# A change to a kernel

A Trainium2 kernel in Tile for eight cores. Each change is traced through the code before it is run; then its result is given, and at the end why.

## The inputs

The reference program's inputs, by name, type and shape, before any split over the cores:

~~~text
x: bfloat16 [16, 256, 32, 32]
L0_conv_gamma: bfloat16 [256]
L0_conv_beta: bfloat16 [256]
L0_conv_w_qkv: bfloat16 [768, 256]
L0_conv_b_qkv: bfloat16 [768]
L0_conv_w_proj: bfloat16 [256, 256]
L0_conv_b_proj: bfloat16 [256]
L1_conv_w1: bfloat16 [1, 2, 3, 3]
L1_conv_b1: bfloat16 [1]
L1_conv_w2: bfloat16 [1, 1, 3, 3]
L1_conv_b2: bfloat16 [1]
L2_conv_gn_w: bfloat16 [256]
L2_conv_gn_b: bfloat16 [256]
L2_conv_wq: bfloat16 [256, 256]
L2_conv_bq: bfloat16 [256]
L2_conv_wk: bfloat16 [256, 256]
L2_conv_bk: bfloat16 [256]
L2_conv_wv: bfloat16 [256, 256]
L2_conv_bv: bfloat16 [256]
L2_conv_wp: bfloat16 [256, 256]
L2_conv_bp: bfloat16 [256]
L3_conv_Wq: bfloat16 [32, 256]
L3_conv_bq: bfloat16 [32]
L3_conv_Wk: bfloat16 [32, 256]
L3_conv_bk: bfloat16 [32]
L3_conv_Wv: bfloat16 [256, 256]
L3_conv_bv: bfloat16 [256]
L3_conv_gamma: bfloat16 [1]
~~~

## The kernel

This version passes the check below. Lines that stand in the diff are not repeated here, as marked.

~~~python
# ... lines 1 to 6 stand in the diff
ALU = mybir.AluOpType
AF = mybir.ActivationFunctionType
AX = mybir.AxisListType
EPS = 1e-5
def input_shard_spec():
    return {"x": (("core_a", "core_b", "hbm"), None, None, None)}
# ... lines 13 to 198 stand in the diff
            g.memset(v[:, :, 256:257], 1.0)
# ... lines 200 to 205 stand in the diff
        return v
    def group_norm(self, x, lay, pool):
        nc = self.nc
        mv = pool.tile([128, 2, 2], F32, tag="mv")
        for k in range(2):
            st = pool.tile([128, 2, 6], F32, tag="bnst", bufs=4)
# ... lines 212 to 228 stand in the diff
        nc.vector.tensor_mul(s[:], va[:], self.gam[lay][:])
        nc.vector.tensor_mul(t[:], gs[:, :, 0], s[:])
        nc.vector.tensor_sub(t[:], self.bet[lay][:], t[:])
        h = pool.tile([128, 2, 1024], BF, tag="h")
# ... lines 233 to 249 stand in the diff
            pv = self.psg.tile([128, 512], F32, tag="G")
            for i in range(2):
                m = 2 * mp + i
                ps = self.pss.tile([128, 1024], F32, tag="S")
                for k in range(2):
                    w = h[:, k, 128 * m:128 * m + 128]
                    for nh in range(2):
# ... lines 257 to 273 stand in the diff
        for m in range(8):
            nc.tensor.matmul(u[:, 0:257], lhsT=P[:, m, 128 * n:128 * n + 128], rhs=V[:, m, 0:257],
# ... lines 276 to 294 stand in the diff
        for n in range(8):
            r = self.rec[:, b, 0, n:n + 1]
# ... lines 297 to 378 stand in the diff
                m = 2 * mp + i
                for k in range(2):
# ... lines 381 to 422 stand in the diff
    with (
        tc.sbuf_pool(name="cst", bufs=1) as cst,
        tc.sbuf_pool(name="stg", bufs=1) as stg,
        tc.sbuf_pool(name="work", bufs=2) as pool,
        tc.tile_pool(name="dr", bufs=1, space=MemoryType.DRAM) as dr,
        tc.psum_pool(name="pss", bufs=2) as pss,
# ... lines 429 to 451 stand in the diff
~~~

## The check

Each version is built for the chip and then run in the instruction-level simulator with its race detector on. The run must end, and the outputs must be finite and agree with the reference within bounds. A version can fail by a data race, a semaphore race, a deadlock, NaN or inf, wrong values, a read of memory that it has not written, or a refusal by the build. The simulator fills memory that was never written with NaN and refuses most reads of bytes that still belong to an earlier tile. Tile gives a tile its slot at its first write; tiles of one tag take their slots in the order in which the code first writes them, while other ready work may be reordered; a deadlock over slots is found when the kernel is built.

## Change 1, to the kernel above

~~~diff
--- before.py
+++ after.py
@@ -1,6 +1,7 @@
 import numpy as np
 from concourse import mybir
 from concourse.bass import MemoryType
+from concourse.libnrt import PhysicalAddress, get_dma_mask_from_physical, logical_to_physical_core_id
 from concourse.masks import make_identity
 BF = mybir.dt.bfloat16
 F32 = mybir.dt.float32
@@ -13,186 +14,85 @@
 class Kern:
     def __init__(self, tc, ins, outs):
         self.tc, self.nc, self.ins, self.out = tc, tc.nc, ins, outs[0]
-    def setup(self, cst, stg, psg):
+    def load(self, cst):
         nc, ins = self.nc, self.ins
-        self.psg = psg
         g = nc.gpsimd
-        self.xs = []
-        for b in range(2):
-            self.xs.append(cst.tile([128, 2, 1024], BF, name=f"x{b}"))
+        self.xs = [cst.tile([128, 2, 1024], BF, name=f"x{b}") for b in range(2)]
         xin = ins["x"]
         def xload(b, k, eng):
             eng.dma_start(out=self.xs[b][:, k], in_=xin[b, 128 * k:128 * (k + 1)].rearrange("p h w -> p (h w)"))
-        xload(0, 0, nc.sync)
-        xload(0, 1, nc.scalar)
         def wload(name, n, eng):
             t = cst.tile([128, n, 256], BF, name="w_" + name)
             eng.dma_start(out=t[:], in_=ins[name].rearrange("(a p) c -> p a c", p=128))
             return t
-        wqkv = wload("L0_conv_w_qkv", 6, nc.sync)
-        wproj = wload("L0_conv_w_proj", 2, nc.scalar)
-        xload(1, 0, nc.sync)
-        xload(1, 1, nc.scalar)
-        wq2 = wload("L2_conv_wq", 2, nc.sync)
-        wk2 = wload("L2_conv_wk", 2, nc.sync)
-        wv2 = wload("L2_conv_wv", 2, nc.sync)
-        wp2 = wload("L2_conv_wp", 2, nc.scalar)
-        wv3 = wload("L3_conv_Wv", 2, nc.scalar)
-        wqk3 = cst.tile([32, 2, 256], BF, name="wqk3")
-        nc.scalar.dma_start(out=wqk3[:, 0], in_=ins["L3_conv_Wq"][:, :])
-        nc.scalar.dma_start(out=wqk3[:, 1], in_=ins["L3_conv_Wk"][:, :])
-        idf = cst.tile([128, 128], F32, name="idf")
-        make_identity(nc, idf[:])
-        ident = cst.tile([128, 128], BF, name="ident")
-        g.tensor_copy(ident[:], idf[:])
-        self.ident = ident
-        gm = cst.tile([128, 128], F32, name="gm")
-        g.memset(gm[:], 0.0)
-        for b in range(4):
-            g.memset(gm[32 * b:32 * b + 32, 32 * b:32 * b + 32], 1.0 / 32)
-        self.gm = gm
-        mhalf = cst.tile([128, 2], F32, name="mhalf")
-        g.memset(mhalf[:], -0.5)
-        self.mhalf = mhalf
-        ones1 = cst.tile([1, 128], BF, name="ones1")
-        g.memset(ones1[:], 1.0)
-        def col(name, n=2, src=None):
+        def col(name, eng, n=2):
             t = cst.tile([128, n], BF, name="c_" + name)
-            s = ins[name] if src is None else src
-            g.dma_start(out=t[:], in_=s.rearrange("(k p) -> p k", p=128))
+            eng.dma_start(out=t[:], in_=ins[name].rearrange("(k p) -> p k", p=128))
             return t
-        def colf(t, n=2):
-            f = cst.tile([128, n], F32, name=t.name + "_f")
-            g.tensor_copy(f[:], t[:])
-            return f
-        gam0 = col("L0_conv_gamma")
-        bet0 = col("L0_conv_beta")
-        bqkv = col("L0_conv_b_qkv", 6)
-        gam2 = col("L2_conv_gn_w")
-        bet2 = col("L2_conv_gn_b")
-        bq2 = col("L2_conv_bq")
-        bv2 = col("L2_conv_bv")
-        bp2 = col("L2_conv_bp")
-        bv3 = col("L3_conv_bv")
+        SP, ACT = nc.sync, nc.scalar
+        xload(0, 0, SP)
+        xload(0, 1, ACT)
+        self.wqkv = wload("L0_conv_w_qkv", 6, SP)
+        self.wproj = wload("L0_conv_w_proj", 2, ACT)
+        gam0 = col("L0_conv_gamma", SP)
+        bet0 = col("L0_conv_beta", ACT)
+        self.bqkv = col("L0_conv_b_qkv", SP, 6)
         rows = cst.tile([1, 32], BF, name="rows")
-        g.dma_start(out=rows[:, 0:18], in_=ins["L1_conv_w1"].rearrange("a b c d -> a (b c d)"))
-        g.dma_start(out=rows[:, 18:27], in_=ins["L1_conv_w2"].rearrange("a b c d -> a (b c d)"))
+        SP.dma_start(out=rows[:, 0:18], in_=ins["L1_conv_w1"].rearrange("a b c d -> a (b c d)"))
+        SP.dma_start(out=rows[:, 18:27], in_=ins["L1_conv_w2"].rearrange("a b c d -> a (b c d)"))
         g.dma_start(out=rows[:, 27:28], in_=ins["L1_conv_b1"].rearrange("(a b) -> a b", a=1))
         g.dma_start(out=rows[:, 28:29], in_=ins["L1_conv_b2"].rearrange("(a b) -> a b", a=1))
         g.dma_start(out=rows[:, 29:30], in_=ins["L3_conv_gamma"].rearrange("(a b) -> a b", a=1))
-        bprow = cst.tile([1, 256], BF, name="bprow")
-        g.dma_start(out=bprow[:], in_=ins["L0_conv_b_proj"].rearrange("(a b) -> a b", a=1))
-        bqk3 = cst.tile([128, 2], BF, name="bqk3")
-        for i in range(4):
-            g.dma_start(out=bqk3[32 * i:32 * i + 32, 0:1], in_=ins["L3_conv_bq"].rearrange("(p a) -> p a", a=1))
-            g.dma_start(out=bqk3[32 * i:32 * i + 32, 1:2], in_=ins["L3_conv_bk"].rearrange("(p a) -> p a", a=1))
-        self.gam = {0: colf(gam0), 2: colf(gam2)}
-        self.bet = {0: colf(bet0), 2: colf(bet2)}
-        self.bqk3 = colf(bqk3)
-        def fold_a(wq, wk, name):
-            t = cst.tile([128, 2, 256], BF, name=name)
-            ps = psg.tile([128, 512], F32, tag="G")
-            for k in range(2):
-                for o in range(2):
-                    nc.tensor.matmul(ps[:, 256 * k:256 * k + 256], lhsT=wq[:, o, 128 * k:128 * k + 128],
-                                     rhs=wk[:, o, :], start=(o == 0), stop=(o == 1))
-            nc.vector.tensor_copy(t[:].rearrange("p a c -> p (a c)"), ps[:])
-            return t
-        def fold_tb(wk, bq, name):
-            t = cst.tile([128, 2], F32, name=name)
-            ps = psg.tile([128, 512], F32, tag="G")
-            for j in range(2):
-                for o in range(2):
-                    nc.tensor.matmul(ps[:, j:j + 1], lhsT=wk[:, o, 128 * j:128 * j + 128], rhs=bq[:, o:o + 1],
-                                     start=(o == 0), stop=(o == 1))
-            nc.vector.tensor_copy(t[:], ps[:, 0:2])
-            return t
-        def transpose_w(w, name):
-            t = cst.tile([128, 2, 256], BF, name=name)
-            ps = psg.tile([128, 2, 256], BF, tag="G")
-            for a in range(2):
-                for b in range(2):
-                    nc.tensor.transpose(ps[:, b, 128 * a:128 * a + 128], w[:, a, 128 * b:128 * b + 128], ident[:])
-            nc.vector.tensor_copy(t[:], ps[:])
-            return t
-        def fold_b(wv, wpT, name):
-            t = cst.tile([128, 2, 256], BF, name=name)
-            ps = psg.tile([128, 512], F32, tag="G")
-            for c in range(2):
-                for v in range(2):
-                    nc.tensor.matmul(ps[:, 256 * c:256 * c + 256], lhsT=wv[:, v, 128 * c:128 * c + 128],
-                                     rhs=wpT[:, v, :], start=(v == 0), stop=(v == 1))
-            nc.vector.tensor_copy(t[:].rearrange("p a c -> p (a c)"), ps[:])
-            return t
-        self.A, self.tb, self.Bm = {}, {}, {}
-        self.A[0] = fold_a(wqkv[:, 0:2], wqkv[:, 2:4], "A0")
-        self.tb[0] = fold_tb(wqkv[:, 2:4], bqkv[:, 0:2], "tb0")
-        wpT0 = transpose_w(wproj, "wpT0")
-        self.Bm[0] = fold_b(wqkv[:, 4:6], wpT0, "Bm0")
-        bvb = stg.tile([128, 2, 128], BF, name="bvb")
-        for v in range(2):
-            g.tensor_copy(bvb[:, v], bqkv[:, 4 + v:5 + v].to_broadcast([128, 128]))
-        ps = psg.tile([128, 512], F32, tag="G")
-        for v in range(2):
-            nc.tensor.matmul(ps[:, 0:256], lhsT=bvb[:, v], rhs=wpT0[:, v], start=(v == 0), stop=False)
-        nc.tensor.matmul(ps[:, 0:256], lhsT=ones1[:], rhs=bprow[:], start=False, stop=True)
-        self.vb0 = cst.tile([128, 2, 256], F32, name="vb0")
-        for i in range(2):
-            nc.vector.tensor_copy(self.vb0[:, i], ps[:, 0:256])
-        ps = psg.tile([128, 512], F32, tag="G")
-        nc.tensor.matmul(ps[:, 0:30], lhsT=ones1[:], rhs=rows[:, 0:30], start=True, stop=True)
-        sc = cst.tile([128, 32], F32, name="sc")
-        nc.vector.tensor_copy(sc[:, 0:30], ps[:, 0:30])
-        self.b1, self.gam3 = sc[:, 27:28], sc[:, 29:30]
-        nb2 = cst.tile([128, 1], F32, name="nb2")
-        nc.vector.tensor_scalar(nb2[:], sc[:, 28:29], -1.0, None, ALU.mult)
-        self.nb2 = nb2
+        self.rows = rows
+        self.bprow = cst.tile([1, 256], BF, name="bprow")
+        g.dma_start(out=self.bprow[:], in_=ins["L0_conv_b_proj"].rearrange("(a b) -> a b", a=1))
+        xload(1, 0, SP)
+        xload(1, 1, ACT)
+        self.wq2 = wload("L2_conv_wq", 2, SP)
+        self.wk2 = wload("L2_conv_wk", 2, SP)
+        self.wv2 = wload("L2_conv_wv", 2, SP)
+        self.wp2 = wload("L2_conv_wp", 2, SP)
+        self.wv3 = wload("L3_conv_Wv", 2, SP)
+        self.wqk3 = cst.tile([32, 2, 256], BF, name="wqk3")
+        SP.dma_start(out=self.wqk3[:, 0], in_=ins["L3_conv_Wq"][:, :])
+        SP.dma_start(out=self.wqk3[:, 1], in_=ins["L3_conv_Wk"][:, :])
+        gam2 = col("L2_conv_gn_w", SP)
+        bet2 = col("L2_conv_gn_b", SP)
+        self.bq2 = col("L2_conv_bq", SP)
+        self.bv2 = col("L2_conv_bv", SP)
+        self.bp2 = col("L2_conv_bp", SP)
+        self.bv3 = col("L3_conv_bv", SP)
+        self.bqk = cst.tile([32, 2], BF, name="bqk")
+        SP.dma_start(out=self.bqk[:, 0:1], in_=ins["L3_conv_bq"].rearrange("(p a) -> p a", a=1))
+        SP.dma_start(out=self.bqk[:, 1:2], in_=ins["L3_conv_bk"].rearrange("(p a) -> p a", a=1))
+        self.gam = {0: gam0, 2: gam2}
+        self.bet = {0: bet0, 2: bet2}
+    def consts(self, cst, stg):
+        nc = self.nc
+        g = nc.gpsimd
+        self.cst, self.stg = cst, stg
+        idf = stg.tile([128, 128], F32, name="idf")
+        make_identity(nc, idf[:])
+        self.ident = cst.tile([128, 128], BF, name="ident")
+        nc.vector.tensor_copy(self.ident[:], idf[:])
+        self.gm = cst.tile([128, 128], F32, name="gm")
+        nc.vector.memset(self.gm[:], 0.0)
+        for b in range(4):
+            nc.vector.memset(self.gm[32 * b:32 * b + 32, 32 * b:32 * b + 32], 1.0 / 32)
+        self.mhalf = cst.tile([128, 2], F32, name="mhalf")
+        g.memset(self.mhalf[:], -0.5)
+        self.ones1 = cst.tile([1, 128], BF, name="ones1")
+        nc.vector.memset(self.ones1[:], 1.0)
         ew = 450
-        e = stg.tile([128, 3, ew + 30], BF, name="e")
-        g.memset(e[:], 0.0)
+        e = stg.tile([128, 3, 480], BF, name="e")
+        nc.vector.memset(e[:], 0.0)
         for d in range(3):
             g.affine_select(out=e[:, d, 0:ew], in_=e[:, d, 0:ew], compare_op=ALU.not_equal, fill=1.0, base=161,
                             pattern=[[-1, ew]], channel_multiplier=1)
         ev = e[:].rearrange("p d (a b) -> p d a b", b=32)
         g.memset(ev[:, 0, :, 0:1], 0.0)
         g.memset(ev[:, 2, :, 1:2], 0.0)
-        self.kt = []
-        for ch in range(3):
-            ps = psg.tile([128, 512], F32, tag="G")
-            n = 0
-            for dh in (-1, 0, 1):
-                for dw in (-1, 0, 1):
-                    wi = 9 * ch + 3 * (dh + 1) + dw + 1
-                    si = stg.tile([128, 128], BF, tag="si", bufs=4)
-                    g.tensor_scalar(si[:], ident[:], sc[:, wi:wi + 1], None, ALU.mult)
-                    st = 33 + 32 * dh + dw
-                    nc.tensor.matmul(ps[:, 0:384], lhsT=si[:], rhs=e[:, dw + 1, st:st + 384], start=(n == 0), stop=(n == 8))
-                    n += 1
-            kt = cst.tile([128, 3, 128], BF, name=f"kt{ch}")
-            nc.vector.tensor_scalar(kt[:].rearrange("p a c -> p (a c)"), ps[:, 0:384],
-                                    1.0 / 256 if ch == 0 else 1.0, None, ALU.mult)
-            self.kt.append(kt)
-        self.A[2] = fold_a(wq2, wk2, "A2")
-        self.tb[2] = fold_tb(wk2, bq2, "tb2")
-        wpT2 = transpose_w(wp2, "wpT2")
-        self.Bm[2] = fold_b(wv2, wpT2, "Bm2")
-        ps = psg.tile([128, 512], F32, tag="G")
-        for j in range(2):
-            for v in range(2):
-                nc.tensor.matmul(ps[:, j:j + 1], lhsT=wpT2[:, v, 128 * j:128 * j + 128], rhs=bv2[:, v:v + 1],
-                                 start=(v == 0), stop=(v == 1))
-        self.pb2 = cst.tile([128, 2], F32, name="pb2")
-        nc.vector.tensor_add(self.pb2[:], ps[:, 0:2], bp2[:])
-        self.wvT3 = transpose_w(wv3, "wvT3")
-        self.wqkT = cst.tile([128, 2, 2, 4, 32], BF, name="wqkT")
-        ps = psg.tile([128, 2, 2, 32], BF, tag="G")
-        for i in range(2):
-            for k in range(2):
-                nc.tensor.transpose(ps[:, i, k, :], wqk3[:, i, 128 * k:128 * k + 128], ident[0:32, 0:32])
-        for c in range(4):
-            nc.vector.tensor_copy(self.wqkT[:, :, :, c, :], ps[:])
-        self.gbv3 = cst.tile([128, 2], F32, name="gbv3")
-        nc.vector.tensor_scalar(self.gbv3[:], bv3[:], self.gam3, None, ALU.mult)
+        self.e = e
         self.vs = []
         for i in range(3):
             v = cst.tile([128, 8, 258], BF, name=f"v{i}")
@@ -200,6 +100,115 @@
             self.vs.append(v)
         self.nv = 0
         self.rec = cst.tile([128, 2, 3, 8], F32, name="rec")
+        self.A, self.tb, self.Bm = {}, {}, {}
+    def fold_a(self, wq, wk, name):
+        nc = self.nc
+        t = self.cst.tile([128, 2, 256], BF, name=name)
+        ps = self.psg.tile([128, 512], F32, tag="G")
+        for k in range(2):
+            for o in range(2):
+                nc.tensor.matmul(ps[:, 256 * k:256 * k + 256], lhsT=wq[:, o, 128 * k:128 * k + 128],
+                                 rhs=wk[:, o, :], start=(o == 0), stop=(o == 1))
+        nc.scalar.activation(t[:].rearrange("p a c -> p (a c)"), ps[:], AF.Copy)
+        return t
+    def fold_cols(self, w, vec, name, add=None):
+        nc = self.nc
+        t = self.cst.tile([128, 2], F32, name=name)
+        ps = self.psg.tile([128, 512], F32, tag="G")
+        for j in range(2):
+            for o in range(2):
+                nc.tensor.matmul(ps[:, j:j + 1], lhsT=w[:, o, 128 * j:128 * j + 128], rhs=vec[:, o:o + 1],
+                                 start=(o == 0), stop=(o == 1))
+        if add is None:
+            nc.vector.tensor_copy(t[:], ps[:, 0:2])
+        else:
+            nc.vector.tensor_add(t[:], ps[:, 0:2], add[:])
+        return t
+    def transpose_w(self, w, name):
+        nc = self.nc
+        t = self.cst.tile([128, 2, 256], BF, name=name)
+        ps = self.psg.tile([128, 2, 256], BF, tag="G")
+        for a in range(2):
+            for b in range(2):
+                nc.tensor.transpose(ps[:, b, 128 * a:128 * a + 128], w[:, a, 128 * b:128 * b + 128], self.ident[:])
+        nc.scalar.activation(t[:], ps[:], AF.Copy)
+        return t
+    def fold_b(self, wv, wpT, name):
+        return self.fold_a(wv, wpT, name)
+    def setup0(self):
+        nc = self.nc
+        wqkv, bqkv = self.wqkv, self.bqkv
+        self.A[0] = self.fold_a(wqkv[:, 0:2], wqkv[:, 2:4], "A0")
+        self.tb[0] = self.fold_cols(wqkv[:, 2:4], bqkv[:, 0:2], "tb0")
+        self.wpT0 = self.transpose_w(self.wproj, "wpT0")
+        self.Bm[0] = self.fold_b(wqkv[:, 4:6], self.wpT0, "Bm0")
+        bvb = self.stg.tile([128, 2, 128], BF, name="bvb")
+        for v in range(2):
+            nc.vector.tensor_copy(bvb[:, v], bqkv[:, 4 + v:5 + v].to_broadcast([128, 128]))
+        ps = self.psg.tile([128, 512], F32, tag="G")
+        for v in range(2):
+            nc.tensor.matmul(ps[:, 0:256], lhsT=bvb[:, v], rhs=self.wpT0[:, v], start=(v == 0), stop=False)
+        nc.tensor.matmul(ps[:, 0:256], lhsT=self.ones1[:], rhs=self.bprow[:], start=False, stop=True)
+        self.vb0 = self.cst.tile([128, 2, 256], F32, name="vb0")
+        for i in range(2):
+            nc.scalar.activation(self.vb0[:, i], ps[:, 0:256], AF.Copy)
+    def setup1(self):
+        nc, cst = self.nc, self.cst
+        ps = self.psg.tile([128, 512], F32, tag="G")
+        nc.tensor.matmul(ps[:, 0:30], lhsT=self.ones1[:], rhs=self.rows[:, 0:30], start=True, stop=True)
+        sc = cst.tile([128, 32], F32, name="sc")
+        nc.vector.tensor_copy(sc[:, 0:30], ps[:, 0:30])
+        self.b1, self.gam3 = sc[:, 27:28], sc[:, 29:30]
+        self.nb2 = cst.tile([128, 1], F32, name="nb2")
+        nc.vector.tensor_scalar(self.nb2[:], sc[:, 28:29], -1.0, None, ALU.mult)
+        self.kt = []
+        for ch in range(3):
+            ps = self.psg.tile([128, 512], F32, tag="G")
+            si = self.stg.tile([128, 9, 128], BF, tag="si", bufs=2)
+            for t in range(9):
+                dh, dw = t // 3 - 1, t % 3 - 1
+                wi = 9 * ch + t
+                if t % 3 != 2:
+                    nc.scalar.activation(si[:, t], self.ident[:], AF.Copy, scale=sc[:, wi:wi + 1])
+                else:
+                    nc.vector.tensor_scalar(si[:, t], self.ident[:], sc[:, wi:wi + 1], None, ALU.mult)
+            for t in range(9):
+                dh, dw = t // 3 - 1, t % 3 - 1
+                st = 33 + 32 * dh + dw
+                nc.tensor.matmul(ps[:, 0:384], lhsT=si[:, t], rhs=self.e[:, dw + 1, st:st + 384], start=(t == 0), stop=(t == 8))
+            kt = cst.tile([128, 3, 128], BF, name=f"kt{ch}")
+            nc.scalar.activation(kt[:].rearrange("p a c -> p (a c)"), ps[:, 0:384], AF.Copy,
+                                 scale=1.0 / 256 if ch == 0 else 1.0)
+            self.kt.append(kt)
+    def setup2(self):
+        self.A[2] = self.fold_a(self.wq2, self.wk2, "A2")
+        yield 0.5
+        self.tb[2] = self.fold_cols(self.wk2, self.bq2, "tb2")
+        wpT2 = self.transpose_w(self.wp2, "wpT2")
+        yield 0.4
+        self.Bm[2] = self.fold_b(self.wv2, wpT2, "Bm2")
+        self.pb2 = self.fold_cols(wpT2, self.bv2, "pb2", add=self.bp2)
+        yield 0.6
+    def setup3(self):
+        nc, cst = self.nc, self.cst
+        self.wvT3 = self.transpose_w(self.wv3, "wvT3")
+        self.wqkT = cst.tile([128, 2, 2, 4, 32], BF, name="wqkT")
+        ps = self.psg.tile([128, 2, 2, 32], BF, tag="G")
+        for i in range(2):
+            for k in range(2):
+                nc.tensor.transpose(ps[:, i, k, :], self.wqk3[:, i, 128 * k:128 * k + 128], self.ident[0:32, 0:32])
+        for c in range(4):
+            nc.vector.tensor_copy(self.wqkT[:, :, :, c, :], ps[:])
+        rep = self.stg.tile([32, 4, 32], BF, name="rep")
+        for c in range(4):
+            nc.vector.tensor_copy(rep[:, c], self.ident[0:32, 0:32])
+        ps = self.psg.tile([128, 512], F32, tag="G")
+        nc.tensor.matmul(ps[:, 0:2], lhsT=rep[:].rearrange("p a b -> p (a b)"), rhs=self.bqk[:], start=True, stop=True)
+        self.bqk3 = cst.tile([128, 2], F32, name="bqk3")
+        nc.vector.tensor_copy(self.bqk3[:], ps[:, 0:2])
+        self.gbv3 = cst.tile([128, 2], F32, name="gbv3")
+        nc.vector.tensor_scalar(self.gbv3[:], self.bv3[:], self.gam3, None, ALU.mult)
+        yield 0.5
     def next_v(self):
         v = self.vs[self.nv % 3]
         self.nv += 1
@@ -212,17 +221,14 @@
             for c in range(2):
                 nc.vector.bn_stats(st[:, c], x[:, k, 512 * c:512 * c + 512])
             nc.vector.bn_aggr(mv[:, k], st[:].rearrange("p a b -> p (a b)"))
-        m2 = pool.tile([128, 2], F32, tag="m2")
-        nc.vector.tensor_mul(m2[:], mv[:, :, 0], mv[:, :, 0])
-        nc.vector.tensor_add(mv[:, :, 1], mv[:, :, 1], m2[:])
+            nc.vector.scalar_tensor_tensor(mv[:, k, 1:2], mv[:, k, 0:1], mv[:, k, 0:1], mv[:, k, 1:2], ALU.mult, ALU.add)
         ps = self.psg.tile([128, 512], F32, tag="G")
         nc.tensor.matmul(ps[:, 0:4], lhsT=self.gm[:], rhs=mv[:].rearrange("p a b -> p (a b)"), start=True, stop=True)
         gs = pool.tile([128, 2, 2], F32, tag="gs")
         nc.vector.tensor_copy(gs[:].rearrange("p a b -> p (a b)"), ps[:, 0:4])
         va = pool.tile([128, 2], F32, tag="va")
         nc.vector.tensor_mul(va[:], gs[:, :, 0], gs[:, :, 0])
-        nc.vector.tensor_sub(va[:], gs[:, :, 1], va[:])
-        nc.vector.tensor_scalar(va[:], va[:], EPS, None, ALU.add)
+        nc.vector.scalar_tensor_tensor(va[:], gs[:, :, 1], EPS, va[:], ALU.add, ALU.subtract)
         nc.gpsimd.tensor_tensor(va[:], va[:], self.mhalf[:], ALU.pow)
         s = pool.tile([128, 2], F32, tag="s")
         t = pool.tile([128, 2], F32, tag="t")
@@ -233,17 +239,21 @@
         for k in range(2):
             nc.vector.tensor_scalar(h[:, k], x[:, k], s[:, k:k + 1], t[:, k:k + 1], ALU.mult, ALU.add)
         return h
-    def attn_scores(self, h, lay, pool):
+    def attn_scores(self, h, lay, pool, res, between=None):
         nc = self.nc
         A, Bm = self.A[lay], self.Bm[lay]
         T = pool.tile([128, 2, 1024], BF, tag="T")
-        for j in range(2):
-            for nh in range(2):
+        for nh in range(2):
+            for j in range(2):
                 ps = self.psg.tile([128, 512], F32, tag="G")
                 for k in range(2):
                     nc.tensor.matmul(ps[:], lhsT=A[:, k, 128 * j:128 * j + 128], rhs=h[:, k, 512 * nh:512 * nh + 512],
                                      start=(k == 0), stop=(k == 1))
-                nc.scalar.activation(T[:, j, 512 * nh:512 * nh + 512], ps[:], AF.Identity, bias=self.tb[lay][:, j:j + 1])
+                if j == 0:
+                    nc.scalar.activation(T[:, j, 512 * nh:512 * nh + 512], ps[:], AF.Identity, bias=self.tb[lay][:, j:j + 1])
+                else:
+                    nc.vector.tensor_scalar(T[:, j, 512 * nh:512 * nh + 512], ps[:], self.tb[lay][:, j:j + 1], None, ALU.add)
+                yield 0.43
         P = pool.tile([128, 8, 1024], BF, tag="P")
         V = self.next_v()
         for mp in range(4):
@@ -257,17 +267,19 @@
                         nc.tensor.matmul(ps[:, 512 * nh:512 * nh + 512], lhsT=w, rhs=T[:, k, 512 * nh:512 * nh + 512],
                                          start=(k == 0), stop=(k == 1))
                 nc.scalar.activation(P[:, m], ps[:], AF.Exp, scale=1.0 / 16)
-            for i in range(2):
-                m = 2 * mp + i
                 for k in range(2):
                     nc.tensor.matmul(pv[:, 256 * i:256 * i + 256], lhsT=h[:, k, 128 * m:128 * m + 128], rhs=Bm[:, k],
                                      start=(k == 0), stop=(k == 1))
-            dst = V[:, 2 * mp:2 * mp + 2, 0:256]
-            if lay == 0:
-                nc.vector.tensor_add(dst, pv[:].rearrange("p (a c) -> p a c", a=2), self.vb0[:])
-            else:
-                nc.vector.tensor_copy(dst, pv[:].rearrange("p (a c) -> p a c", a=2))
-        return P, V
+                if between is not None:
+                    between(m)
+                if i == 1:
+                    dst = V[:, 2 * mp:2 * mp + 2, 0:256]
+                    if lay == 0:
+                        nc.vector.tensor_add(dst, pv[:].rearrange("p (a c) -> p a c", a=2), self.vb0[:])
+                    else:
+                        nc.vector.tensor_copy(dst, pv[:].rearrange("p (a c) -> p a c", a=2))
+                yield 1.1
+        res += [P, V]
     def pv(self, P, V, n, r):
         nc = self.nc
         u = self.psu.tile([128, 512], F32, tag="U")
@@ -276,19 +288,29 @@
                              start=(m == 0), stop=(m == 7))
         nc.vector.reciprocal(r, u[:, 256:257])
         return u
-    def layer0(self, b, pool):
+    def layer0(self, b, pool, res):
         nc = self.nc
         x = self.xs[b]
-        xT = pool.tile([128, 8, 256], BF, tag="xT")
-        for q in range(2):
-            ps = self.psg.tile([128, 4, 256], BF, tag="G")
-            for i in range(4):
-                for k in range(2):
-                    n = 4 * q + i
-                    nc.tensor.transpose(ps[:, i, 128 * k:128 * k + 128], x[:, k, 128 * n:128 * n + 128], self.ident[:])
-            nc.vector.tensor_copy(xT[:, 4 * q:4 * q + 4], ps[:])
         h = self.group_norm(x, 0, pool)
-        P, V = self.attn_scores(h, 0, pool)
+        if b == 0:
+            self.setup0()
+        yield 3.0
+        xT = pool.tile([128, 8, 256], BF, tag="xT", bufs=1)
+        hold = []
+        def xt(m):
+            if m % 4 == 0:
+                t = self.psg.tile([128, 4, 256], BF, tag="G", name="xtps")
+                hold[:] = [t]
+            for k in range(2):
+                nc.tensor.transpose(hold[0][:, m % 4, 128 * k:128 * k + 128], x[:, k, 128 * m:128 * m + 128], self.ident[:])
+            if m % 4 == 3:
+                nc.vector.tensor_copy(xT[:, m - 3:m + 1], hold[0][:])
+        att = []
+        yield from self.attn_scores(h, 0, pool, att)
+        P, V = att
+        for m in range(8):
+            xt(m)
+        yield 0.9
         y = pool.tile([128, 8, 256], BF, tag="y")
         ys = pool.tile([128, 8], F32, tag="ys")
         ym = pool.tile([128, 8], F32, tag="ym")
@@ -297,82 +319,113 @@
             u = self.pv(P, V, n, r)
             nc.vector.scalar_tensor_tensor(y[:, n], u[:, 0:256], r, xT[:, n], ALU.mult, ALU.add,
                                            accum_out=ys[:, n:n + 1])
-            if n % 4 == 3:
-                nc.vector.tensor_reduce(ym[:, n - 3:n + 1], y[:, n - 3:n + 1], AX.X, ALU.max)
-        return y, ys, ym
+            if n % 2 == 1:
+                nc.vector.tensor_reduce(ym[:, n - 1:n + 1], y[:, n - 1:n + 1], AX.X, ALU.max)
+            yield 0.87
+        res += [y, ys, ym]
     def conv(self, ps, src, kt, start, stop):
         nc = self.nc
         for t in range(3):
             nc.tensor.matmul(ps, lhsT=kt[:, t], rhs=src[:, 2 - t:10 - t], start=(start and t == 0), stop=(stop and t == 2))
-    def layer1(self, b, y, ys, ym, pool):
+    def layer1(self, b, y, ys, ym, pool, res):
         nc = self.nc
         cin = pool.tile([128, 3, 10], BF, tag="cin")
         nc.gpsimd.memset(cin[:], 0.0)
         nc.vector.tensor_copy(cin[:, 0, 1:9], ys[:])
         nc.vector.tensor_copy(cin[:, 1, 1:9], ym[:])
+        w12 = pool.tile([128, 8], F32, tag="w12")
+        nc.vector.scalar_tensor_tensor(w12[:], ys[:], 1.0 / 256, ym[:], ALU.mult, ALU.add)
+        yield 2.0
         ps = self.psg.tile([128, 512], F32, tag="G")
         self.conv(ps[:, 0:8], cin[:, 0], self.kt[0], True, False)
         self.conv(ps[:, 0:8], cin[:, 1], self.kt[1], False, True)
         w3 = pool.tile([128, 8], F32, tag="w3")
         nc.vector.tensor_scalar(w3[:], ps[:, 0:8], self.b1, 0.0, ALU.add, ALU.max)
-        w12 = pool.tile([128, 8], F32, tag="w12")
-        nc.vector.scalar_tensor_tensor(w12[:], ys[:], 1.0 / 256, ym[:], ALU.mult, ALU.add)
         nc.vector.tensor_add(cin[:, 2, 1:9], w12[:], w3[:])
+        yield 1.5
         ps = self.psg.tile([128, 512], F32, tag="G")
         self.conv(ps[:, 0:8], cin[:, 2], self.kt[2], True, True)
         w = pool.tile([128, 8], F32, tag="w")
         nc.scalar.activation(w[:], ps[:, 0:8], AF.Exp, scale=-1.0, bias=self.nb2[:])
         nc.vector.tensor_scalar(w[:], w[:], 1.0, None, ALU.add)
         nc.vector.reciprocal(w[:], w[:])
-        dg = pool.tile([128, 8, 128], BF, tag="dg")
+        dg = pool.tile([128, 8, 128], BF, tag="dg", bufs=1)
         for n in range(8):
             nc.vector.tensor_scalar(dg[:, n], self.ident[:], w[:, n:n + 1], None, ALU.mult)
+        yield 2.5
         z = pool.tile([128, 2, 1024], BF, tag="z")
-        for q in range(2):
-            for k in range(2):
+        for k in range(2):
+            for q in range(2):
                 ps = self.psg.tile([128, 512], F32, tag="G")
                 for i in range(4):
                     n = 4 * q + i
                     nc.tensor.matmul(ps[:, 128 * i:128 * i + 128], lhsT=y[:, n, 128 * k:128 * k + 128], rhs=dg[:, n],
                                      start=True, stop=True)
                 nc.scalar.activation(z[:, k, 512 * q:512 * q + 512], ps[:], AF.Copy)
-        return z
+                yield 0.3
+        res.append(z)
     def back(self, ub, q, k):
         ps = self.psg.tile([128, 512], BF, tag="G")
         for i in range(4):
             self.nc.tensor.transpose(ps[:, 128 * i:128 * i + 128], ub[:, 4 * q + i, 128 * k:128 * k + 128], self.ident[:])
         return ps
-    def layer2(self, b, z, pool):
+    def layer2(self, b, z, pool, res):
         nc = self.nc
         h = self.group_norm(z, 2, pool)
-        P, V = self.attn_scores(h, 2, pool)
-        ub = pool.tile([128, 8, 256], BF, tag="ub")
+        yield 4.5
+        att = []
+        yield from self.attn_scores(h, 2, pool, att)
+        P, V = att
+        ub = pool.tile([128, 8, 256], BF, tag="ub", bufs=1)
         z3 = pool.tile([128, 2, 1024], BF, tag="z3")
         for q in range(2):
             for i in range(4):
                 n = 4 * q + i
                 r = self.rec[:, b, 1, n:n + 1]
                 u = self.pv(P, V, n, r)
-                nc.vector.tensor_scalar(ub[:, n], u[:, 0:256], r, None, ALU.mult)
+                nc.scalar.activation(ub[:, n], u[:, 0:256], AF.Copy, scale=r)
+                yield 0.87
+            if q == 1:
+                yield 0.8
             for k in range(2):
                 ps = self.back(ub, q, k)
                 nc.vector.scalar_tensor_tensor(z3[:, k, 512 * q:512 * q + 512], ps[:], self.pb2[:, k:k + 1],
                                                z[:, k, 512 * q:512 * q + 512], ALU.add, ALU.add)
-        return z3
-    def layer3(self, b, z3, pool, o):
-        nc = self.nc
-        qk = []
-        for i in range(2):
-            t = pool.tile([128, 1024], BF, tag=f"qk{i}")
-            for nh in range(2):
+                yield 0.3
+        res.append(z3)
+    def layer3(self, b, z3, pool, o, done):
+        nc = self.nc
+        qk = [pool.tile([128, 1024], BF, tag=f"qk{i}", bufs=1, name=f"qk{i}") for i in range(2)]
+        yield 0.5
+        for nh in range(2):
+            for i in (1, 0):
                 ps = self.psg.tile([128, 512], F32, tag="G")
                 for k in range(2):
                     nc.tensor.matmul(ps[:], lhsT=self.wqkT[:, i, k].rearrange("p a d -> p (a d)"),
                                      rhs=z3[:, k, 512 * nh:512 * nh + 512], start=(k == 0), stop=(k == 1))
-                nc.vector.tensor_scalar(t[:, 512 * nh:512 * nh + 512], ps[:], self.bqk3[:, i:i + 1], None, ALU.add)
-            qk.append(t)
+                if i == 0:
+                    nc.vector.tensor_scalar(qk[i][:, 512 * nh:512 * nh + 512], ps[:], self.bqk3[:, i:i + 1], None, ALU.add)
+                else:
+                    nc.scalar.activation(qk[i][:, 512 * nh:512 * nh + 512], ps[:], AF.Identity, bias=self.bqk3[:, i:i + 1])
+                yield 0.43
         q4, k4 = qk
         V = self.next_v()
+        P = pool.tile([128, 8, 1024], BF, tag="P")
+        ub = pool.tile([128, 8, 256], BF, tag="ub", bufs=1)
+        w = 1024 // len(o)
+        qpo = 4 // len(o)
+        def scores(qt):
+            for g in range(2):
+                ps = self.pss.tile([128, 4, 256], F32, tag="S")
+                for i in (0, 2, 1, 3):
+                    m = 4 * g + i
+                    rg = 32 * (2 * (g % 2) + i // 2)
+                    nc.tensor.matmul(ps[:, i], lhsT=k4[rg:rg + 32, 128 * m:128 * m + 128],
+                                     rhs=q4[rg:rg + 32, 256 * qt:256 * qt + 256], start=True, stop=True)
+                dst = P[:, 4 * g:4 * g + 4, 256 * qt:256 * qt + 256]
+                nc.scalar.activation(dst, ps[:], AF.Exp, scale=float(32 ** -0.5))
+                nc.vector.tensor_scalar(dst, dst, float(np.exp(-10.0)), float(np.exp(10.0)), ALU.max, ALU.min)
+        scores(0)
         for mp in range(4):
             pv = self.psg.tile([128, 512], F32, tag="G")
             for i in range(2):
@@ -381,42 +434,59 @@
                     nc.tensor.matmul(pv[:, 256 * i:256 * i + 256], lhsT=z3[:, k, 128 * m:128 * m + 128], rhs=self.wvT3[:, k],
                                      start=(k == 0), stop=(k == 1))
             nc.vector.tensor_copy(V[:, 2 * mp:2 * mp + 2, 0:256], pv[:].rearrange("p (a c) -> p a c", a=2))
-        P = pool.tile([128, 8, 1024], BF, tag="P")
-        ub = pool.tile([128, 8, 256], BF, tag="ub")
-        for nh in range(2):
-            for mp in range(4):
-                ps = self.pss.tile([128, 2, 512], F32, tag="S")
-                for i in range(2):
-                    m = 2 * mp + i
-                    rg = 32 * (m % 4)
-                    nc.tensor.matmul(ps[:, i], lhsT=k4[rg:rg + 32, 128 * m:128 * m + 128],
-                                     rhs=q4[rg:rg + 32, 512 * nh:512 * nh + 512], start=True, stop=True)
-                dst = P[:, 2 * mp:2 * mp + 2, 512 * nh:512 * nh + 512]
-                nc.scalar.activation(dst, ps[:], AF.Exp, scale=float(32 ** -0.5))
-                nc.vector.tensor_scalar(dst, dst, float(np.exp(-10.0)), float(np.exp(10.0)), ALU.max, ALU.min)
-            for i in range(4):
-                n = 4 * nh + i
+            yield 0.43
+        for qt in range(4):
+            if qt < 3:
+                scores(qt + 1)
+                yield 0.5
+            for i in range(2):
+                n = 2 * qt + i
                 r = self.rec[:, b, 2, n:n + 1]
                 u = self.pv(P, V, n, r)
                 rg = pool.tile([128, 1], F32, tag="rg", bufs=4)
                 nc.vector.tensor_scalar(rg[:], r, self.gam3, None, ALU.mult)
-                nc.vector.tensor_scalar(ub[:, n], u[:, 0:256], rg[:], None, ALU.mult)
+                nc.scalar.activation(ub[:, n], u[:, 0:256], AF.Copy, scale=rg[:])
+                yield 0.87
+            ps = self.psg.tile([128, 2, 256], BF, tag="G")
             for k in range(2):
-                ps = self.back(ub, nh, k)
-                nc.vector.scalar_tensor_tensor(o[nh][:, k], ps[:], self.gbv3[:, k:k + 1],
-                                               z3[:, k, 512 * nh:512 * nh + 512], ALU.add, ALU.add)
-    def gather(self, cc, b, nh, o, every, sem):
-        nc = self.nc
-        cc.remote_dma_broadcast_einops(every[:], o[:].rearrange("p a c -> p (a c)"), remote_sem=sem,
-                                        repeat="R p f -> S R p f" if b == 0 else "R p f -> S p R f")
-    def store(self, cc, b, nh, every, sem):
-        nc = self.nc
-        cc.wait_inc(sem, 16, acquire=[every[:]])
-        for k in range(2):
-            for r in range(8):
-                dst = self.out[2 * r + b, 128 * k:128 * k + 128].rearrange("p h w -> p (h w)")[:, 512 * nh:512 * nh + 512]
-                src = every[r, :, 512 * k:512 * k + 512] if b == 0 else every[:, r, 512 * k:512 * k + 512]
-                nc.sync.dma_start(out=dst, in_=src)
+                for i in range(2):
+                    n = 2 * qt + i
+                    nc.tensor.transpose(ps[:, k, 128 * i:128 * i + 128], ub[:, n, 128 * k:128 * k + 128], self.ident[:])
+            for k in range(2):
+                oi, of = qt // qpo, 256 * (qt % qpo)
+                nc.vector.scalar_tensor_tensor(o[oi][:, k, of:of + 256], ps[:, k], self.gbv3[:, k:k + 1],
+                                               z3[:, k, 256 * qt:256 * qt + 256], ALU.add, ALU.add)
+            if (qt + 1) % qpo == 0:
+                done(qt // qpo)
+            yield 0.3
+    def gather(self, cc, b, i, o, recv, sem):
+        nc, tc = self.nc, self.tc
+        w = o[i].shape[-1]
+        def dst(r):
+            return self.out[2 * r + b].rearrange("(k p) h w -> p k (h w)", p=128)[:, :, w * i:w * i + w]
+        for arm in tc.SwitchCoreId([mybir.EngineType.Pool, mybir.EngineType.SP], n=128):
+            rank = arm.logical % 8
+            root = logical_to_physical_core_id(arm.logical - rank, arm.node_id_4, trn_type="TRN2")
+            pa = PhysicalAddress.from_phys(root)
+            if rank:
+                mask = get_dma_mask_from_physical(arm.pa.phys, root)
+                cc.remote_dma(recv[rank - 1], o[i][:], remote_sem=sem, pid=pa.pnc, routing_id=pa.rid, dma_engine_mask=mask)
+                continue
+            senders = [logical_to_physical_core_id(arm.logical + r, arm.node_id_4, trn_type="TRN2") for r in range(1, 8)]
+            total = sum(get_dma_mask_from_physical(p, root).bit_count() for p in senders)
+            cc.wait_entry_barrier(synchronizes=[recv[0]])
+            cc.wait_inc(sem, total, acquire=recv)
+            nc.sync.dma_start(out=dst(0), in_=o[i][:])
+            for r in range(1, 8):
+                nc.sync.dma_start(out=dst(r), in_=recv[r - 1])
+def interleave(gens):
+    live = [[c, g] for c, g in gens]
+    while live:
+        live.sort(key=lambda e: e[0])
+        try:
+            live[0][0] += next(live[0][1])
+        except StopIteration:
+            live.pop(0)
 def kernel(tc, ins, outs):
     nc = tc.nc
     kn = Kern(tc, ins, outs)
@@ -429,23 +499,34 @@
         tc.psum_pool(name="psu", bufs=2) as psu,
         tc.psum_pool(name="psg", bufs=2) as psg,
     ):
-        kn.pss, kn.psu = pss, psu
-        kn.setup(cst, stg, psg)
-        every = [[dr.tile([8, 128, 1024], BF, name=f"every0{nh}") for nh in range(2)],
-                 [cst.tile([128, 8, 1024], BF, name=f"every1{nh}") for nh in range(2)]]
-        o = [[cst.tile([128, 2, 512], BF, name=f"o{b}{nh}") for nh in range(2)] for b in range(2)]
-        y, z, z3 = {}, {}, {}
+        kn.pss, kn.psu, kn.psg = pss, psu, psg
+        kn.load(cst)
+        kn.consts(cst, stg)
+        slices = [2, 4]
+        o, recv = [], []
         for b in range(2):
-            y[b] = kn.layer0(b, pool)
-        for b in range(2):
-            z[b] = kn.layer1(b, *y[b], pool)
-            z3[b] = kn.layer2(b, z[b], pool)
-        with tc.collective(replica_groups=[list(range(8))], shared_outs=[every[b][nh][:] for b in range(2) for nh in range(2)],
-                           sems=4) as cc:
-            for b in range(2):
-                kn.layer3(b, z3[b], pool, o[b])
-                for nh in range(2):
-                    kn.gather(cc, b, nh, o[b][nh], every[b][nh], cc.sems[2 * b + nh])
-            for b in range(2):
-                for nh in range(2):
-                    kn.store(cc, b, nh, every[b][nh], cc.sems[2 * b + nh])
+            w = 1024 // slices[b]
+            o.append([cst.tile([128, 2, w], BF, name=f"o{b}{i}") for i in range(slices[b])])
+            if b == 0:
+                tiles = [dr.tile([7, 128, 2, w], BF, name=f"recv{b}{i}") for i in range(slices[b])]
+                recv.append([[t[r] for r in range(7)] for t in tiles])
+            else:
+                tiles = [cst.tile([128, 7, 2, w], BF, name=f"recv{b}{i}") for i in range(slices[b])]
+                recv.append([[t[:, r] for r in range(7)] for t in tiles])
+            kn.recv_tiles = getattr(kn, "recv_tiles", []) + [t[:] for t in tiles]
+        with tc.collective(replica_groups=[list(range(8))], shared_outs=kn.recv_tiles, sems=sum(slices)) as cc:
+            def image(b):
+                r0, r1, r2 = [], [], []
+                yield from kn.layer0(b, pool, r0)
+                if b == 0:
+                    kn.setup1()
+                yield from kn.layer1(b, *r0, pool, r1)
+                if b == 0:
+                    yield from kn.setup2()
+                yield from kn.layer2(b, r1[0], pool, r2)
+                if b == 0:
+                    yield from kn.setup3()
+                def done(i):
+                    kn.gather(cc, b, i, o[b], recv[b][i], cc.sems[sum(slices[:b]) + i])
+                yield from kn.layer3(b, r2[0], pool, o[b], done)
+            interleave([(0.0, image(0)), (13.0, image(1))])
~~~

### Trace

1. The hunks, in order.
 - Imports: `PhysicalAddress` and core-id helpers for the new `gather`.
 - `setup` becomes `load`, `consts`, `fold_*`, `setup0`..`setup3`. Tag "G" in `psg`, tag "si" now `[128, 9, 128]` with `bufs=2`; `gam`, `bet` stay bf16.
 - `group_norm`: two pairs of vector operations fused.
 - `attn_scores`: a generator, j and nh exchanged, T drained by two engines.
 - `layer0`: `xT` with `bufs=1`, transposes after the scores. `layer1`: `dg` with `bufs=1`, z loops exchanged.
 - `layer2`: `ub` with `bufs=1`. `layer3`: `qk0`, `qk1`, `ub` with `bufs=1`, scores in quarters.
 - `gather`: sends to rank 0, `recv` tiles, semaphores by slice. `interleave`: merges two generators by clock.
 - `kernel`: slices `[2, 4]`, two images at 0.0 and 13.0.

2. Setup names. `psg` and `psu` are set on `kn` before `load`. `self.wqkv`, `bqkv`, `wproj`, `rows`, `bprow`, `wq2`, `wk2`, `wv2`, `wp2`, `wv3`, `wqk3`, `bqk`, `bv3` are all loaded in `load`. `sc[:, 0:30]` is written in `setup1` before `self.gam3` is read in `setup3`. `self.e` gets its memset over all 480 columns; the last read is `st + 384` = 66 + 384 = 450. Does image 1 reach `self.A[0]` or `self.kt` before they exist? It starts at 13.0, after `setup0` at 0.0, and enters layer 1 near 34, after `setup1` near 21. Every name exists when read.

3. `group_norm`. mean·mean + var gives E[x²] in `mv[:, k, 1:2]`; (E[x²] + EPS) − mean² equals the former pair. The arithmetic holds.

4. Layer 3 PSUM. `ps` is `[128, 4, 256]` F32, two banks: i = 0, 1 in the first, i = 2, 3 in the second. For g = 0, `rg` is 0, 0, 32, 32; for g = 1 it is 64, 64, 96, 96. Do two row tiles write one bank? The Trainium skill's PSUM page says different row tiles writing one bank at once collide; here each bank has a single row tile. Pools S, U and G take 4 + 2 + 2 = 8 banks, so PSUM fits.

5. Clocks of `interleave`: the image with the lower clock runs to its next yield. Image 0: layer 0 yields 3.0, 4 × 0.43, 8 × 1.1, 0.9, 8 × 0.87, ending at 21.38. Layer 1 adds 2.0 + 1.5 + 2.5 + 4 × 0.3, giving 28.58. `setup2` adds 1.5, giving 30.08. Layer 2 adds 4.5 + 1.72 + 8.8, so its first `self.pv` comes at 45.10; it ends after 8 × 0.87, 4 × 0.3 and 0.8, at 54.06. `setup3` gives 54.56. Layer 3: 0.5 and 1.72 give 56.78, four 0.43 give 58.50, the qt = 0 `yield 0.5` gives 59.00.
 Image 1: starts at 13.0, layer 0 ends at 34.38, layer 1 at 41.58, layer 2 reaches its first `self.pv` at 41.58 + 4.5 + 1.72 + 8.8 = 56.60.

6. Tag "P", two slots. First writes up to image 0 layer 3: image 0 layer 0 (4.72), image 1 layer 0 (17.72), image 0 layer 2 (36.30), image 1 layer 2 (47.80), image 0 layer 3 (56.78). Each newcomer's slot was last read before: 20.51, 33.51, and near 52 for the fifth. Nothing waits on later code.
 `self.vs`, three buffers taken in turn: the fourth taker (image 1 layer 2) reuses that of image 0 layer 0, long read. No live V is overwritten.

7. Tag "ub", one slot, in both `layer2` and `layer3`. Image 0 layer 2 uses it from 45.10 to about 53.76. Image 1 layer 2 writes it first at 56.60, by `nc.scalar.activation(ub[:, n], u[:, 0:256], AF.Copy, scale=r)`, and last reads it in `self.back(ub, q, k)` at 65.26. Image 0 layer 3 writes its own first at 59.00, by the same form with `scale=rg[:]`. So two lives of a one-slot tag overlap in the code: 56.60 to 65.26 and 59.00 to about 67.9. The second must wait for all accesses to the first. Is that only a delay, given that other ready work may be reordered?

8. That depends on what image 1 needs to finish. Its `u` comes from `self.psu.tile([128, 512], F32, tag="U")`, `bufs=2`, shared with image 0. First writes of "U" in code order:
 - image 1 n = 0, 1, 2 at 56.60, 57.47, 58.34;
 - image 0 n = 0 at 59.00;
 - image 1 n = 3 at 59.21;
 - image 0 n = 1 at 59.87;
 - image 1 n = 4 at 60.68, its q = 1 starting after 4 × 0.87 + 2 × 0.3;
 - image 0 n = 2 at 61.54.
 Image 0 n = 0 gets a slot once image 1 n = 1 or 2 is drained. Its last reader is the activation into image 0's `ub`, which has no slot, so this "U" slot is held. Image 1 n = 3 uses the other one and drains into image 1's own `ub`. Image 0 n = 1 comes next in the tag's order, takes that slot, and its reader waits for the same `ub`. Both "U" slots are now held.

9. Can image 1 n = 4 go ahead? It needs a "U" slot, and tiles of one tag are first written in code order, so it cannot precede image 0 n = 1. Image 1's `ub` is released only after the q = 1 transposes of n = 4..7. The cycle: image 0 `ub` waits for image 1 `ub`, that waits for image 1 n = 4, that waits for a "U" slot, that waits for image 0 `ub`. No reordering of other work opens it, since the cycle has only slots and true dependencies. The 2.4 gap between 56.60 and 59.00 makes the order clear of rounding.

10. Remaining places. `recv` tiles for image 1 take 4 × 7 × 2 × 256 × 2 = 28,672 bytes a partition against 32,768 for the former `every1` tiles. `gather` on rank 0 waits for `total`, the sum of the senders' mask bits, on a semaphore per slice; how the helper counts lies outside the printed lines. `xT` lives 13.52 to 20.51 and 26.52 to 33.51, without overlap. `dg` lives 24.88 to 28.28 and 37.88 to 41.28, also apart.

11. Weighing. The "ub" and "U" cycle is certain on every schedule, because it follows from code order alone, and slot cycles are found when the kernel is built, before any value or semaphore matters. Nothing found in steps 2 to 6 or 10 comes earlier. The forecast is a deadlock over slots at the build.

Verdict before the run: it deadlocks (chance of passing: 4 in 100).

### Result

The version deadlocked.

~~~text
concourse.bass_interp.DeadlockException: Deadlock detected!
Tile ub_1353 (needed by I-1440, InstActivation from kernel.py::448) is waiting for a slot of tag 'ub' (without tag= or offset=, a tile's tag is its name) of pool 'work' (bufs=1); all of that tag's slots are held by ub_1339.
Tile u_1477 (needed by I-1478, InstMatmult from kernel.py::287) is waiting for a slot of tag 'U' of pool 'psu' (bufs=2); all of that tag's slots are held by u_1428, u_1452.
If the tiles on a line above must be live at the same time, raise bufs= for their tag or give some of them another tag.
Core 0, ins I-1479, InstMatmult from kernel.py::287 deadlocked waiting for instruction I-1478, InstMatmult from kernel.py::287 to start in instruction I-1479
Core 0, ins I-1480, InstMatmult from kernel.py::287 deadlocked waiting for instruction I-1479, InstMatmult from kernel.py::287 to start in instruction I-1480
Core 0, ins I-1486, InstReciprocal from kernel.py::289 deadlocked waiting for instruction I-1485, InstMatmult from kernel.py::287 to complete in instruction I-1486
Core 0, ins I-1487, InstActivation from kernel.py::386 deadlocked waiting for instruction I-1485, InstMatmult from kernel.py::287 to complete in instruction I-1487
Core 0, ins I-1487, InstActivation from kernel.py::386 deadlocked waiting for instruction I-1486, InstReciprocal fro
~~~

## Trying a fix

Steps 7 to 9 found this fault. `ub_1353` is image 0's layer 3 tile, `ub_1339` image 1's layer 2 tile; `u_1477` waits behind `u_1428` and `u_1452`. The message is cut at I-1487. Layer 3 needs its own one-slot tag.

~~~diff
--- before.py
+++ after.py
@@ -412,5 +412,5 @@
         V = self.next_v()
         P = pool.tile([128, 8, 1024], BF, tag="P")
-        ub = pool.tile([128, 8, 256], BF, tag="ub", bufs=1)
+        ub = pool.tile([128, 8, 256], BF, tag="ub3", bufs=1)
         w = 1024 // len(o)
         qpo = 4 // len(o)
~~~

Image 0's layer 3 drains now need no slot of image 1's layer 2, so every "U" tile drains. On tag "ub3", image 0 ends at 67.86 and image 1 starts at 70.00. The new slot costs 4,096 bytes a partition; the printed tiles add up to roughly 180,000 of about 208 KiB, so it should fit. The larger risk is the never-run `gather`, whose count against `total` the deadlock may have hidden. Chance of passing: 75 in 100.

The patched version passed the check.

The run confirms that with "ub3" the kernel builds and that `gather`, with its count `total`, ends cleanly under the detector; the patched version was not run on a chip. The patch cures the fault for the check and gives up only 4,096 bytes a partition. Both images still share "ub" and "ub3", and those lives stay apart by the yields and by 13.0 alone: 53.76 against 56.60, and 67.86 against 70.00.

## Why change 1 failed

The deciding rule is the check's: tiles of one tag are first written in code order. A waiting user of "ub" can therefore fill tag "U" ahead of tiles that the holder of "ub" still has to write.

Before the change a plain loop emitted the layers one after the other. All accesses of one layer to its `ub` stood in the code before the next layer's first, and "ub" had the two slots of pool "work". `interleave` and `bufs=1` removed both.

On a chip. The build stops while the instructions are being ordered, so no program exists and nothing reaches a chip.

The trace in hindsight. The cause is the one forecast; steps 7 to 9 decided it, and they hold.

The result settles step 7's question: the wait is more than a delay. The count in `gather`, left open in step 10, was run in the patched version, and the check found no fault in it.

To carry over. When two generators are interleaved over one pool, check each tag that both use, those with `bufs=1` first: if the waiting user comes to hold every slot of a second tag and cannot release them before it gets its slot of the first, and the current holder still needs that second tag, later in code order, before its own last access to the first, the slots deadlock.
